# A change to a kernel

A Trainium2 kernel in Tile for eight cores. Each change is traced through the code before it is run; then its result is given, and at the end why.

## The inputs

From the reference program:

~~~python
kernel_name = 'mk_flamingo_gated_d1_seqx_r8_c1f298'
~~~

The reference program's inputs, by name, type and shape, before any split over the cores:

~~~text
x: bfloat16 [32, 64, 256]
ctx_2048: bfloat16 [32, 64, 256]
g_xattn: bfloat16 [1]
g_ffn: bfloat16 [1]
L0_xattn_Wq: bfloat16 [256, 256]
L0_xattn_bq: bfloat16 [256]
L0_xattn_Wkv: bfloat16 [256, 512]
L0_xattn_bkv: bfloat16 [512]
L0_xattn_Wp: bfloat16 [256, 256]
L0_xattn_bp: bfloat16 [256]
L0_ffn_router_weight: bfloat16 [8, 256]
L0_ffn_gate_up_proj: bfloat16 [8, 352, 256]
L0_ffn_down_proj: bfloat16 [8, 256, 176]
L0_ffn_sh_gate_w: bfloat16 [704, 256]
L0_ffn_sh_up_w: bfloat16 [704, 256]
L0_ffn_sh_down_w: bfloat16 [256, 704]
L0_ffn_shared_gate_w: bfloat16 [1, 256]
~~~

## The kernel

This version passes the check below.

~~~python
import numpy as np
import concourse.bass as bass
from concourse import mybir
from concourse.kernels.custom_comms.mesh import tile_mesh_allgather_device, tile_mesh_alltoall_device
AF = mybir.ActivationFunctionType
ALU = mybir.AluOpType
AX = mybir.AxisListType
ENG = mybir.EngineType
F32 = mybir.dt.float32
F16 = mybir.dt.float16
BF = mybir.dt.bfloat16
GROUPS = [list(range(8))]
CORE = ("core_a", "core_b", "hbm")
MAGIC = 12582912.0
NT = 16
LEAD = 7
def input_shard_spec():
    return {
        "L0_xattn_Wq": (None, CORE),
        "L0_xattn_bq": (CORE,),
    }
def kernel(tc, ins, outs):
    nc = tc.nc
    x = ins["x"][:, :, :].rearrange("b s d -> (b s) d")
    ctx = ins["ctx_2048"][:, :, :].rearrange("b s d -> (b s) d")
    out = outs[0][:, :, :].rearrange("b s d -> (b s) d")
    Wq, bq = ins["L0_xattn_Wq"], ins["L0_xattn_bq"]
    Wkv, bkv = ins["L0_xattn_Wkv"], ins["L0_xattn_bkv"]
    Wp, bp = ins["L0_xattn_Wp"], ins["L0_xattn_bp"]
    rw, gup, dwn = ins["L0_ffn_router_weight"], ins["L0_ffn_gate_up_proj"], ins["L0_ffn_down_proj"]
    sg, su, sd = ins["L0_ffn_sh_gate_w"], ins["L0_ffn_sh_up_w"], ins["L0_ffn_sh_down_w"]
    sgw = ins["L0_ffn_shared_gate_w"]
    pid = nc.partition_id()
    cst_np = np.zeros((128, 257), np.float32)
    cst_np[:, 0:128] = np.eye(128)
    for h in range(2):
        for d in range(16):
            cst_np[h * 16 + d, 128 + h * 32 + d] = 1.0
    cst_np[64:, 256] = 255.0
    cst_d = nc.inline_tensor(cst_np, name="cst_c")
    ind_np = np.zeros((9, 2176), np.float16)
    for f in range(2112):
        ind_np[min(f // 176, 8), f] = 1.0
    ind_d = nc.inline_tensor(ind_np, name="ind_c")
    dd = nc.dram_tensor("down_cols", [256, 2176], BF)
    with (
        tc.sbuf_pool(name="const", bufs=1) as cp,
        tc.sbuf_pool(name="work", bufs=2) as wp,
        tc.sbuf_pool(name="epool", bufs=11) as ep,
        tc.psum_pool(name="ps1", bufs=2) as ps1,
        tc.psum_pool(name="ps2", bufs=3) as ps2,
        tc.psum_pool(name="ps3", bufs=1) as ps3,
    ):
        ctxT = cp.tile([128, 2, 2048], BF, name="ctxT")
        xT = cp.tile([128, 2, 2048], BF, name="xT")
        sqT = cp.tile([128, 2, 2048], BF, name="sqT")
        wkv = cp.tile([128, 2, 64], BF, name="wkv")
        bkv_s = cp.tile([128, 64], BF, name="bkv_s")
        wq = cp.tile([128, 2, 32], BF, name="wq")
        cst = cp.tile([128, 257], F32, name="cst")
        bqb = cp.tile([128, 32], BF, name="bqb")
        gts = cp.tile([128, 2], BF, name="gts")
        bpb = cp.tile([128, 256], BF, name="bpb")
        wps = cp.tile([128, 2, 256], BF, name="wps")
        rws = cp.tile([9, 256], BF, name="rws")
        xown = cp.tile([128, 2, 256], BF, name="xown")
        wgT = cp.tile([128, 2, 2112], BF, name="wgT")
        wuT = cp.tile([128, 2, 2112], BF, name="wuT")
        dT = cp.tile([128, 17, 256], BF, name="dT")
        ind = cp.tile([9, 17, 128], F16, name="ind")
        ident = cst[:, 0:128]
        nc.vector.memset(bkv_s[:], 0.0)
        def tr(eng, dst, src, r0, r1):
            eng.dma_start_transpose(out=dst[:, :, r0:r1], in_=src[r0:r1, :])
        tbl = cp.tile([1, 1], F32, name="tbl")
        nc.vector.memset(tbl[:], 0.0)
        xh = cp.tile([128, 2, 256], BF, name="xh")
        tr(nc.sync, ctxT, ctx, 0, 512)
        with nc.allow_non_contiguous_dma(reason="column slices of the kv weights"):
            for p in range(2):
                nc.scalar.dma_start(
                    out=wkv[:, :, p * 32 : p * 32 + 32],
                    in_=Wkv[:, bass.ds(pid * 32 + p * 256, 32)].rearrange("(k p) n -> p k n", p=128),
                )
            nc.scalar.dma_start(
                out=bkv_s[0:1, :],
                in_=bkv[:].rearrange("(p n) -> p n", p=2)[:, bass.ds(pid * 32, 32)].unsqueeze(0),
            )
        nc.scalar.activation(tbl[:], tbl[:], AF.Sqrt)
        nc.gpsimd.dma_start(out=wq[:], in_=Wq[:, :].rearrange("(k p) n -> p k n", p=128))
        nc.gpsimd.dma_start(out=xh[:], in_=x[0:256, :].rearrange("(t p) d -> p t d", p=128))
        nc.gpsimd.dma_start(out=cst[:], in_=cst_d[:, :])
        nc.gpsimd.dma_start(out=bqb[:], in_=bq[:].partition_broadcast(128))
        tr(nc.sync, xT, x, 0, 256)
        tr(nc.sync, ctxT, ctx, 512, 1024)
        tr(nc.sync, ctxT, ctx, 1024, 1536)
        tr(nc.sync, ctxT, ctx, 1536, 2048)
        tr(nc.sync, xT, x, 256, 1024)
        tr(nc.sync, xT, x, 1024, 2048)
        nc.sync.dma_start(out=gts[:, 0:1], in_=ins["g_xattn"][:].partition_broadcast(128))
        nc.sync.dma_start(out=gts[:, 1:2], in_=ins["g_ffn"][:].partition_broadcast(128))
        nc.sync.dma_start(out=rws[0:8, :], in_=rw[:, :])
        nc.sync.dma_start(out=rws[8:9, :], in_=sgw[:, :])
        nc.sync.dma_start(out=ind[:], in_=ind_d[:, :].rearrange("e (c r) -> e c r", r=128))
        nc.sync.dma_start(out=bpb[:], in_=bp[:].partition_broadcast(128))
        nc.sync.dma_start(out=wps[:], in_=Wp[:, :].rearrange("(k p) n -> p k n", p=128))
        for g in range(2):
            nc.sync.dma_start(out=xown[:, g, :], in_=x[bass.ds(pid * 128 + g * 1024, 128), :])
        nc.sync.dma_start(
            out=dd[:, 0:1408].rearrange("h (e i) -> h e i", e=8), in_=dwn[:, :, :].rearrange("e h i -> h e i")
        )
        nc.sync.dma_start(out=dd[:, 1408:2112], in_=sd[:, :])
        nc.sync.dma_start(out=dd[:, 2112:2176], in_=sd[:, 0:64])
        for e in range(8):
            nc.sync.dma_start_transpose(out=wgT[:, :, e * 176 : (e + 1) * 176], in_=gup[e, 0:176, :])
            nc.sync.dma_start_transpose(out=wuT[:, :, e * 176 : (e + 1) * 176], in_=gup[e, 176:352, :])
        nc.sync.dma_start_transpose(out=wgT[:, :, 1408:2112], in_=sg[:, :])
        nc.sync.dma_start_transpose(out=wuT[:, :, 1408:2112], in_=su[:, :])
        nc.sync.dma_start_transpose(out=dT[:], in_=dd[:, :])
        zer = cp.tile([128, 512], BF, name="zer")
        nc.vector.memset(zer[:], 0.0)
        sel0 = cp.tile([128, 128], BF, name="sel0")
        nc.vector.memset(sel0[:], 0.0)
        nc.vector.memset(sel0[0:1, :], 1.0)
        ones32 = cp.tile([32, 128], F32, name="ones32")
        nc.vector.memset(ones32[:], 1.0)
        o256 = cp.tile([128, 128], BF, name="o256")
        nc.vector.memset(o256[:], 1.0 / 256.0)
        k1024 = cp.tile([128, 1], F16, name="k1024")
        nc.vector.memset(k1024[:], 1024.0)
        one16 = cp.tile([128, 1], BF, name="one16")
        nc.vector.memset(one16[:], 1.0 / 256.0)
        mhalf = cp.tile([128, NT], F32, name="mhalf")
        nc.vector.memset(mhalf[:], -0.5)
        Kn = cp.tile([128, NT, 2, 64], BF, name="Kn")
        Qn = cp.tile([128, NT, 2, 64], BF, name="Qn")
        nc.gpsimd.memset(Kn[:, :, :, 50:64], 0.0)
        nc.gpsimd.memset(Kn[:, :, :, 48:50], 1.0)
        nc.gpsimd.memset(Qn[:, :, :, 48:64], 0.0)
        Vst = cp.tile([128, NT, 128], F16, name="Vst")
        nc.gpsimd.memset(Vst[:, :, 64:128], 1.0)
        for h in range(2):
            nc.gpsimd.memset(Vst[:, :, h * 32 + 16 : h * 32 + 32], 0.0)
        identb = cp.tile([128, 128], BF, name="identb")
        bq4 = cp.tile([128, 32], F32, name="bq4")
        wc = cp.tile([128, 2, 32], F32, name="wc")
        wch = cp.tile([128, 2, 2, 33], BF, name="wch")
        cms = cp.tile([128, 32], F32, name="cms")
        nc.vector.memset(wch[:, 0, :, 32:33], 1.0 / 256.0)
        nc.vector.memset(wch[:, 1, :, 32:33], 0.0)
        KT = cp.tile([128, 2048], BF, name="KT")
        ks = cp.tile([128, NT, 64], F32, name="ks")
        rs = cp.tile([128, NT], F32, name="rs")
        qs = cp.tile([128, NT, 34], F32, name="qs")
        QT1 = cp.tile([128, 2048], BF, name="QT1")
        QT2 = cp.tile([128, 2048], BF, name="QT2")
        svc = cp.tile([128, 2], F32, name="svc")
        vof = cp.tile([128, 1], F32, name="vof")
        tg = cp.tile([128, 2], F32, name="tg")
        rwT = cp.tile([128, 2, 9], F32, name="rwT")
        osend = [cp.tile([128, 8, 18], F32, name=f"osend{g}") for g in range(2)]
        orecv = [cp.tile([128, 8, 18], F32, name=f"orecv{g}") for g in range(2)]
        def quant(src, dst, n, order, name, te):
            sh = [128, n, 2, 16]
            lo_at, hi2_at = (16, 32) if order == "k" else (32, 16)
            am, sc, ri = (cp.tile([128, n, 2], F32, name=f"{v}{name}") for v in ("am", "sc", "ri"))
            qi, qh = (cp.tile(sh, F32, name=f"{v}{name}") for v in ("qi", "qh"))
            nc.vector.tensor_reduce(am[:], src, AX.X, ALU.max, apply_absolute_value=True)
            yield
            nc.vector.tensor_scalar(sc[:], am[:], 1.0 / 127.0, 1e-8, ALU.mult, ALU.max)
            yield
            nc.vector.reciprocal(ri[:], sc[:])
            yield
            te.tensor_tensor(qi[:], src, ri[:].unsqueeze(3).to_broadcast(sh), ALU.mult)
            yield
            nc.vector.tensor_scalar(qi[:], qi[:], MAGIC, MAGIC + 127.0, ALU.add, ALU.min)
            yield
            nc.vector.tensor_scalar(qi[:], qi[:], MAGIC - 127.0, MAGIC, ALU.max, ALU.subtract)
            yield
            hi = dst[:, :, :, 0:16]
            scb = sc[:].unsqueeze(3).to_broadcast(sh)
            if te is nc.vector:
                nc.vector.tensor_tensor(hi, qi[:], scb, ALU.mult)
            te.tensor_tensor(qh[:], qi[:], scb, ALU.mult)
            yield
            if te is not nc.vector:
                nc.scalar.copy(hi, qh[:])
                yield
            te.tensor_tensor(dst[:, :, :, lo_at : lo_at + 16], qh[:], hi, ALU.subtract)
            nc.scalar.copy(dst[:, :, :, hi2_at : hi2_at + 16], hi)
            yield
        def run(*gens, steps=None):
            gens = list(gens)
            n = 0
            while gens and (steps is None or n < steps):
                for g in list(gens):
                    try:
                        next(g)
                    except StopIteration:
                        gens.remove(g)
                n += 1
        V = {}
        def k_proj(q):
            pool, tag = (ps1, "s1") if q < 2 else (ps2, "s2")
            kv = pool.tile([128, 4, 64], F32, tag=tag, name="kvp")
            for j in range(4):
                t = q * 4 + j
                for k in range(2):
                    nc.tensor.matmul(
                        kv[:, j, :], ctxT[:, k, t * 128 : (t + 1) * 128], wkv[:, k, :], start=(k == 0), stop=False
                    )
                nc.tensor.matmul(kv[:, j, :], sel0[:], bkv_s[:], start=False, stop=True)
            nc.scalar.copy(ks[:, q * 4 : q * 4 + 4, :], kv[:])
        def k_quant(q):
            src = ks[:, q * 4 : q * 4 + 4, 0:32].rearrange("p t (h d) -> p t h d", h=2)
            return quant(src, Kn[:, q * 4 : q * 4 + 4, :, :], 4, "k", f"k{q}", nc.vector)
        def k_trans(q):
            tp = ps2.tile([128, 512], BF, tag="s2", name="ktp")
            for j in range(4):
                nc.tensor.transpose(
                    tp[:, j * 128 : (j + 1) * 128], Kn[:, q * 4 + j, :, :].rearrange("p h c -> p (h c)"), identb[:]
                )
            nc.scalar.copy(KT[:, q * 512 : (q + 1) * 512], tp[:])
        def squares(t0, n):
            c = slice(t0 * 128, (t0 + n) * 128)
            if t0 == 2:
                nc.gpsimd.tensor_tensor(sqT[:, :, c], xT[:, :, c], xT[:, :, c], ALU.mult)
            else:
                nc.scalar.activation(sqT[:, :, c], xT[:, :, c], AF.Square)
        def q_proj(t0, n):
            qp = ps2.tile([128, n, 34], F32, tag="s2", name="qp")
            for j in range(n):
                c = slice((t0 + j) * 128, (t0 + j + 1) * 128)
                for k in range(2):
                    for s in range(2):
                        nc.tensor.matmul(
                            qp[:, j, 0:33],
                            xT[:, k, c],
                            wch[:, s, k, :],
                            start=(k == 0 and s == 0),
                            stop=(k == 1 and s == 1),
                        )
            for j in range(n):
                c = slice((t0 + j) * 128, (t0 + j + 1) * 128)
                for k in range(2):
                    nc.tensor.matmul(qp[:, j, 33:34], sqT[:, k, c], one16[:], start=(k == 0), stop=(k == 1))
            nc.scalar.copy(qs[:, t0 : t0 + n, :], qp[:])
        def q_norm(t0, n):
            te = nc.gpsimd
            sl = slice(t0, t0 + n)
            m2 = cp.tile([128, n], F32, name=f"m2{t0}")
            v = cp.tile([128, n], F32, name=f"v{t0}")
            mean = qs[:, sl, 32]
            te.tensor_tensor(m2[:], mean, mean, ALU.mult)
            te.tensor_tensor(v[:], qs[:, sl, 33], m2[:], ALU.subtract)
            te.tensor_scalar(v[:], v[:], 0.0, 1e-5, ALU.max, ALU.add)
            nc.scalar.activation(m2[:], v[:], AF.Sqrt)
            yield
            nc.vector.reciprocal(rs[:, sl], m2[:])
            q = cp.tile([128, n, 32], F32, name=f"qn{t0}")
            te.tensor_tensor(q[:], qs[:, sl, 0:32], rs[:, sl].unsqueeze(2).to_broadcast([128, n, 32]), ALU.mult)
            te.tensor_tensor(q[:], q[:], bq4[:].unsqueeze(1).to_broadcast([128, n, 32]), ALU.add)
            yield
            src = q[:].rearrange("p t (h d) -> p t h d", h=2)
            yield from quant(src, Qn[:, sl, :, :], n, "q", f"q{t0}", te)
        def q_stats():
            st = cp.tile([128, 2, 6], F32, name="qst")
            mv = cp.tile([128, 2, 2], F32, name="qmv")
            nc.vector.bn_stats(st[:, 0, :], xh[:, 0, :])
            yield
            nc.vector.bn_stats(st[:, 1, :], xh[:, 1, :])
            yield
            for j in range(2):
                nc.vector.bn_aggr(mv[:, j, :], st[:, j, :])
            yield
            ve = cp.tile([128, 2], F32, name="qve")
            nc.vector.tensor_scalar(ve[:], mv[:, :, 1], 1e-5, None, ALU.add)
            nc.gpsimd.tensor_tensor(rs[:, 0:2], ve[:], mhalf[:, 0:2], ALU.pow)
            yield
        def q_weights(cm):
            nc.vector.tensor_copy(cms[:], cm[:])
            yield
            nc.vector.tensor_tensor(wc[:], wq[:], cms[:].unsqueeze(1).to_broadcast([128, 2, 32]), ALU.subtract)
            yield
            nc.vector.tensor_scalar(wc[:], wc[:], 0.25, None, ALU.mult)
            yield
            nc.vector.tensor_copy(wch[:, 0, :, 0:32], wc[:])
            yield
            nc.vector.tensor_tensor(wch[:, 1, :, 0:32], wc[:], wch[:, 0, :, 0:32], ALU.subtract)
            yield
        def q_first():
            qp = ps2.tile([128, 2, 32], F32, tag="s2", name="qp0")
            for j in range(2):
                c = slice(j * 128, (j + 1) * 128)
                for k in range(2):
                    for w in range(2):
                        nc.tensor.matmul(
                            qp[:, j, :],
                            xT[:, k, c],
                            wch[:, w, k, 0:32],
                            start=(k == 0 and w == 0),
                            stop=(k == 1 and w == 1),
                        )
            q = cp.tile([128, 2, 32], F32, name="qn0")
            V["q0"] = (qp, q)
        def q_first_quant():
            qp, q = V["q0"]
            for j in range(2):
                nc.vector.scalar_tensor_tensor(q[:, j, :], qp[:, j, :], rs[:, j : j + 1], bq4[:], ALU.mult, ALU.add)
            yield
            src = q[:].rearrange("p t (h d) -> p t h d", h=2)
            yield from quant(src, Qn[:, 0:2, :, :], 2, "q", "q0", nc.vector)
        def q_trans(t0, n):
            tp = ps2.tile([128, n * 128], BF, tag="s2", name="qtp")
            for j in range(n):
                nc.tensor.transpose(
                    tp[:, j * 128 : (j + 1) * 128], Qn[:, t0 + j, :, :].rearrange("p h c -> p (h c)"), identb[:]
                )
            nc.scalar.copy(QT1[:, t0 * 128 : (t0 + n) * 128], tp[:])
        def v_scale(part):
            if part == 0:
                V["vam"] = vam = cp.tile([128, 32], F32, name="vam")
                nc.vector.tensor_reduce(
                    vam[:], ks[:, :, 32:64].rearrange("p t c -> p c t"), AX.X, ALU.max, apply_absolute_value=True
                )
                return
            vam = V["vam"]
            vp = ps3.tile([128, 512], F32, tag="acc", name="vp")
            nc.tensor.transpose(vp[0:32, 0:128], vam[:], ident)
            V["vp"] = vp
        def v_bcast(part):
            if part == 1:
                vp2 = ps3.tile([128, 512], F32, tag="acc", name="vp2")
                nc.tensor.matmul(vp2[:, 0:32], ones32[:], V["dg"][:], start=True, stop=True)
                nc.tensor.matmul(vp2[:, 32:33], cst[0:32, 128:256], V["sv"][:], start=True, stop=True)
                V["rvb"] = rvb = cp.tile([128, 33], F32, name="rvb")
                nc.scalar.copy(rvb[:], vp2[:, 0:33])
                return
            V["sv"] = sv = cp.tile([32, 1], F32, name="sv")
            nc.vector.tensor_reduce(sv[:], V["vp"][0:32, 0:128], AX.X, ALU.max)
            nc.vector.tensor_scalar(sv[:], sv[:], 1.0 / 127.0, 1e-8, ALU.mult, ALU.max)
            rv = cp.tile([32, 1], F32, name="rv")
            nc.vector.reciprocal(rv[:], sv[:])
            dg = cp.tile([32, 32], F32, name="dg")
            nc.vector.tensor_scalar(dg[:], cst[0:32, 0:32], rv[:], None, ALU.mult)
            V["dg"] = dg
        def v_scaled():
            rvb = V["rvb"]
            vq = cp.tile([128, NT, 32], F32, name="vq")
            nc.gpsimd.tensor_tensor(
                vq[:], ks[:, :, 32:64], rvb[:, 0:32].unsqueeze(1).to_broadcast([128, NT, 32]), ALU.mult
            )
            nc.gpsimd.tensor_tensor(svc[:, 0:1], rvb[:, 32:33], cst[:, 256:257], ALU.add)
            nc.gpsimd.tensor_scalar(svc[:, 1:2], rvb[:, 32:33], -1.0, 0.0, ALU.mult, ALU.add)
            V["vq"] = vq
        def v_round():
            vq = V["vq"]
            nc.vector.tensor_scalar(vq[:], vq[:], MAGIC, MAGIC + 127.0, ALU.add, ALU.min)
            for h in range(2):
                nc.vector.tensor_scalar(
                    Vst[:, :, h * 32 : h * 32 + 16],
                    vq[:, :, h * 16 : h * 16 + 16],
                    MAGIC - 127.0,
                    MAGIC,
                    ALU.max,
                    ALU.subtract,
                )
        def v_sum():
            vsp = ps3.tile([128, 512], F32, tag="acc", name="vsp")
            for t in range(NT):
                nc.tensor.matmul(vsp[:, 0:1], Vst[:, t, :], k1024[:], start=(t == 0), stop=(t == NT - 1))
            nc.scalar.activation(vof[:], vsp[:, 0:1], AF.Identity, scale=svc[:, 1:2])
        mp, nm, Et, Rt, acc, accs = {}, {}, {}, {}, {}, {}
        S1 = {}
        def scores(i):
            t, kc = i // 4, i % 4
            S1[i] = s = ps1.tile([128, 2, 512], F32, tag="s1", name="s1")
            for h in range(2):
                nc.tensor.matmul(
                    s[:, h, :],
                    QT1[64 * h : 64 * h + 64, t * 128 : (t + 1) * 128],
                    KT[64 * h : 64 * h + 64, kc * 512 : (kc + 1) * 512],
                    start=True,
                    stop=True,
                )
        def row_max(i):
            t, kc = i // 4, i % 4
            if kc == 0:
                mp[t] = wp.tile([128, 4, 2], F32, name="mp")
            nc.vector.tensor_reduce(mp[t][:, kc, :], S1[i][:], AX.X, ALU.max)
            if kc == 3:
                nm[t] = wp.tile([128, 2], F32, name="nm")
                nc.vector.tensor_reduce(nm[t][:], mp[t][:].rearrange("p k h -> p h k"), AX.X, ALU.max, negate=True)
        def neg_max(t):
            nc.gpsimd.tensor_copy(Qn[:, t, :, 48:49], nm[t][:].unsqueeze(2))
            nc.gpsimd.tensor_tensor(Qn[:, t, :, 49:50], nm[t][:].unsqueeze(2), Qn[:, t, :, 48:49], ALU.subtract)
        def q2_trans(t):
            pool, tag = (ps3, "acc") if t < 15 else (ps1, "s1")
            tp = pool.tile([128, 128], BF, tag=tag, name="q2p")
            nc.tensor.transpose(tp[:], Qn[:, t, :, :].rearrange("p h c -> p (h c)"), identb[:])
            nc.scalar.copy(QT2[:, t * 128 : (t + 1) * 128], tp[:])
        def scores_t(j):
            tj, kj = j // 4, j % 4
            Et[j] = ep.tile([128, 2, 4, 128], F16, name="E")
            s2 = [ps2.tile([128, 4, 128], F32, tag="s2", name="s2") for _ in range(2)]
            for a in range(4):
                kt = kj * 4 + a
                for h in range(2):
                    nc.tensor.matmul(
                        s2[h][:, a, :],
                        KT[64 * h : 64 * h + 64, kt * 128 : (kt + 1) * 128],
                        QT2[64 * h : 64 * h + 64, tj * 128 : (tj + 1) * 128],
                        start=True,
                        stop=True,
                    )
            for h in range(2):
                nc.scalar.activation(Et[j][:, h, :, :], s2[h][:], AF.Exp)
            Rt[j] = ep.tile([128, 2, 4, 128], F16, name="R")
            eng = nc.vector if j >= 57 else nc.gpsimd
            eng.tensor_scalar(
                Rt[j][:].rearrange("p h a q -> p (h a q)"),
                Et[j][:].rearrange("p h a q -> p (h a q)"),
                255.0,
                1024.0,
                ALU.mult,
                ALU.add,
            )
        def values(js):
            for j in js:
                tj, kj = j // 4, j % 4
                if kj == 0:
                    acc[tj] = ps3.tile([128, 128], F32, tag="acc", name="acc")
                for a in range(4):
                    kt = kj * 4 + a
                    for m in range(4):
                        src = (Rt if m < 2 else Et)[j][:, m % 2, a, :]
                        nc.tensor.matmul(
                            acc[tj][32 * m : 32 * m + 32, :],
                            Vst[:, kt, 32 * m : 32 * m + 32],
                            src,
                            start=(kt == 0),
                            stop=(kt == NT - 1),
                            skip_group_check=True,
                        )
        def drain(t):
            accs[t] = wp.tile([128, 128], F32, name="accs")
            if t < 12:
                nc.scalar.activation(accs[t][:], acc[t][:], AF.Identity, bias=vof[:], scale=svc[:, 0:1])
            else:
                nc.vector.tensor_scalar(accs[t][:], acc[t][:], svc[:, 0:1], vof[:], ALU.mult, ALU.add)
        def out_trans(t):
            pool, tag = (ps3, "acc") if t < 12 else (ps1, "s1")
            op = pool.tile([128, 128], F32, tag=tag, name="op")
            nc.tensor.transpose(op[:], accs[t][:], ident)
            accs[t] = op
        def out_send(t):
            op4 = accs[t][:].rearrange("p (g c) -> p g c", c=32)
            o = osend[t // 8]
            copy = nc.scalar.copy if t < 12 else nc.vector.tensor_copy
            copy(o[:, t % 8, 0:16].bitcast(BF).rearrange("p (h d) -> p h d", h=2), op4[:, 0:2, 0:16])
            copy(o[:, t % 8, 16:18], op4[:, 2:4, 0])
        def exchange(g):
            tile_mesh_alltoall_device(tc, orecv[g][:], osend[g][:], replica_groups=GROUPS)
        F = [{}, {}]
        def fps(g):
            return ps1 if g == 0 else ps2
        def ftag(g):
            return "s1" if g == 0 else "s2"
        def warm(n):
            w = ps1.tile([128, 512], F32, tag="s1", name="warm")
            for _ in range(n):
                nc.tensor.matmul(w[:], zer[:, 0:128], zer[:], start=True, stop=True)
        def f_bias(g):
            F[g]["xb"] = xb = cp.tile([128, 256], F32, name=f"xb{g}")
            nc.vector.scalar_tensor_tensor(xb[:], bpb[:], tg[:, 0:1], xown[:, g, :], ALU.mult, ALU.add)
        def f_onorm(g):
            rz = wp.tile([128, 8, 2], F32, name="rz")
            F[g]["on"] = on = wp.tile([128, 8, 32], BF, name="on")
            nc.vector.reciprocal(rz[:], orecv[g][:, :, 16:18])
            nc.vector.tensor_tensor(
                on[:].rearrange("p r (h d) -> p r h d", h=2),
                orecv[g][:, :, 0:16].bitcast(BF).rearrange("p r (h d) -> p r h d", h=2),
                rz[:].unsqueeze(3).to_broadcast([128, 8, 2, 16]),
                ALU.mult,
            )
        def f_proj(g):
            on = F[g]["on"]
            tp = ps2.tile([128, 2, 128], BF, tag="s2", name="otp")
            for k in range(2):
                nc.tensor.transpose(tp[:, k, :], on[:].rearrange("p r c -> p (r c)")[:, k * 128 : (k + 1) * 128], identb[:])
            oT = wp.tile([128, 2, 128], BF, name="oT")
            (nc.scalar.copy if g == 0 else nc.vector.tensor_copy)(oT[:], tp[:])
            F[g]["oT"] = oT
        def f_wp(g):
            oT = F[g]["oT"]
            y = ps2.tile([128, 256], F32, tag="s2", name="y")
            for k in range(2):
                nc.tensor.matmul(y[:], oT[:, k, :], wps[:, k, :], start=(k == 0), stop=(k == 1))
            if g == 0:
                ys = cp.tile([128, 256], F32, name="ys")
                nc.scalar.copy(ys[:], y[:])
                y = ys
            F[g]["y"] = y
        def f_resid(g):
            F[g]["x1"] = x1 = cp.tile([128, 256], F32, name=f"x1{g}")
            nc.vector.scalar_tensor_tensor(x1[:], F[g]["y"][:], tg[:, 0:1], F[g]["xb"][:], ALU.mult, ALU.add)
            st2 = wp.tile([128, 6], F32, name="st2")
            F[g]["mv2"] = mv2 = wp.tile([128, 2], F32, name="mv2")
            nc.vector.bn_stats(st2[:], x1[:])
            nc.vector.bn_aggr(mv2[:], st2[:])
            F[g]["rstd"] = rstd = wp.tile([128, 1], F32, name="rstd")
            ve = wp.tile([128, 1], F32, name="ve")
            nc.vector.tensor_scalar(ve[:], mv2[:, 1:2], 1e-5, None, ALU.add)
            nc.gpsimd.tensor_tensor(rstd[:], ve[:], mhalf[:, 0:1], ALU.pow)
        def f_norm(g):
            F[g]["xcb"] = xcb = wp.tile([128, 256], BF, name="xcb")
            F[g]["xc"] = xc = wp.tile([128, 256], F32, name="xc")
            for o in (xcb, xc):
                nc.vector.tensor_scalar(o[:], F[g]["x1"][:], F[g]["mv2"][:, 0:1], F[g]["rstd"][:], ALU.subtract, ALU.mult)
        def f_xt(g):
            xb = ps2.tile([128, 2, 128], BF, tag="s2", name="xbp")
            for k in range(2):
                nc.tensor.transpose(xb[:, k, :], F[g]["xcb"][:, k * 128 : (k + 1) * 128], identb[:])
            F[g]["xnT"] = xnT = cp.tile([128, 2, 128], BF, name=f"xnT{g}")
            nc.scalar.copy(xnT[:], xb[:])
        def f_xft(g):
            xp = ps2.tile([128, 2, 128], F32, tag="s2", name="xp")
            for k in range(2):
                nc.tensor.transpose(xp[:, k, :], F[g]["xc"][:, k * 128 : (k + 1) * 128], ident)
            F[g]["xf"] = xf = wp.tile([128, 2, 128], F32, name="xf")
            (nc.scalar.copy if g == 0 else nc.vector.tensor_copy)(xf[:], xp[:])
        def f_route(g):
            xf = F[g]["xf"]
            lg = fps(g).tile([128, 9], F32, tag=ftag(g), name="lg")
            for k in range(2):
                nc.tensor.matmul(lg[:], xf[:, k, :], rwT[:, k, :], start=(k == 0), stop=(k == 1))
            F[g]["ls"] = ls = wp.tile([128, 9], F32, name="ls")
            nc.vector.tensor_copy(ls[:], lg[:])
            F[g]["m8"] = m8 = wp.tile([128, 8], F32, name="m8")
            nc.vector.max(m8[:], ls[:, 0:8])
            td2 = wp.tile([128, 2], F32, name="td2")
            nc.vector.tensor_tensor(td2[:, 0:1], m8[:, 0:1], m8[:, 1:2], ALU.subtract)
            nc.vector.tensor_copy(td2[:, 1:2], ls[:, 8:9])
            F[g]["td2"] = td2
        def f_tanh(g):
            td2 = F[g]["td2"]
            F[g]["th"] = th = wp.tile([128, 2], F32, name="th")
            nc.scalar.activation(th[:], td2[:], AF.Tanh, scale=0.5)
        def f_combine(g):
            ls, m8, th = F[g]["ls"], F[g]["m8"], F[g]["th"]
            u2 = wp.tile([128, 1], F32, name="u2")
            nc.vector.tensor_scalar(u2[:], th[:, 0:1], -0.5, 0.5, ALU.mult, ALU.add)
            F[g]["cb"] = cb = cp.tile([128, 9], F32, name=f"cb{g}")
            c2 = wp.tile([128, 8], F32, name="c2")
            nc.vector.tensor_scalar(cb[:, 0:8], ls[:, 0:8], m8[:, 1:2], u2[:], ALU.is_ge, ALU.mult)
            nc.vector.tensor_scalar(c2[:], ls[:, 0:8], m8[:, 0:1], th[:, 0:1], ALU.is_ge, ALU.mult)
            nc.vector.tensor_tensor(cb[:, 0:8], cb[:, 0:8], c2[:], ALU.add)
            nc.vector.tensor_scalar(cb[:, 8:9], th[:, 1:2], 0.5, 0.5, ALU.mult, ALU.add)
        def chunks(b):
            return range(4 * b, min(4 * b + 4, 17))
        def rows(c):
            return 128 if c < 16 else 64
        def f_cbt(g):
            tp = fps(g).tile([9, 128], F32, tag=ftag(g), name="cbp")
            nc.tensor.transpose(tp[:], F[g]["cb"][:], ident)
            F[g]["cbT"] = cbT = cp.tile([9, 128], F16, name=f"cbT{g}")
            nc.vector.tensor_copy(cbT[:], tp[:])
            F[g]["cbS"] = cp.tile([128, 17, 128], F16, name="cbS")
        def f_cbs(g, b, copy):
            p = fps(g).tile([128, 4, 128], F32, tag=ftag(g), name="cbb")
            cs = chunks(b)
            pr = rows(cs[0])
            for i, c in enumerate(cs):
                nc.tensor.matmul(p[0:pr, i, :], ind[:, c, 0:pr], F[g]["cbT"][:], start=True, stop=True)
            copy(F[g]["cbS"][0:pr, cs[0] : cs[-1] + 1, :], p[0:pr, 0 : len(cs), :])
        def f_gates(g, b):
            if g == 0 and b == 2:
                G = [ps2.tile([128, 4, 128], F32, tag="s2", name="G2") for _ in range(2)]
            else:
                G2 = ps1.tile([128, 2, 4, 128], F32, tag="s1", name="G")
                G = [G2[:, u, :, :] for u in range(2)]
            F[g]["G", b] = G
            for i, c in enumerate(chunks(b)):
                pr = rows(c)
                for u, w in ((0, wgT), (1, wuT)):
                    for k in range(2):
                        nc.tensor.matmul(
                            G[u][0:pr, i, :],
                            w[:, k, c * 128 : c * 128 + pr],
                            F[g]["xnT"][:, k, :],
                            start=(k == 0),
                            stop=(k == 1),
                        )
        def f_act(g, b):
            G, cs = F[g]["G", b], chunks(b)
            n, pr = len(cs), rows(cs[0])
            sl = wp.tile([128, 4, 128], F32, name="sl")
            nc.scalar.activation(sl[0:pr, 0:n, :], G[0][0:pr, 0:n, :], AF.Silu)
            F[g]["h1", b] = h1 = cp.tile([128, 4, 128], BF, name=f"h1{b}")
            nc.vector.tensor_tensor(h1[0:pr, 0:n, :], sl[0:pr, 0:n, :], G[1][0:pr, 0:n, :], ALU.mult)
        def f_comb(g, b):
            cs = chunks(b)
            n, pr = len(cs), rows(cs[0])
            F[g]["hT", b] = hT = cp.tile([128, 4, 128], BF, name=f"hT{b}")
            nc.vector.tensor_tensor(
                hT[0:pr, 0:n, :], F[g]["h1", b][0:pr, 0:n, :], F[g]["cbS"][0:pr, cs[0] : cs[-1] + 1, :], ALU.mult
            )
        def f_down(g, b):
            if b == 0:
                F[g]["z"] = ps3.tile([128, 256], F32, tag="acc", name="z")
            for i, c in enumerate(chunks(b)):
                pr = rows(c)
                nc.tensor.matmul(
                    F[g]["z"][:], F[g]["hT", b][0:pr, i, :], dT[0:pr, c, :], start=(c == 0), stop=(c == 16)
                )
        def f_out(g):
            F[g]["fo"] = fo = cp.tile([128, 256], BF, name=f"fo{g}")
            nc.vector.scalar_tensor_tensor(fo[:], F[g]["z"][:], tg[:, 1:2], F[g]["x1"][:], ALU.mult, ALU.add)
        def f_store(g):
            fa = cp.tile([128, 8, 256], BF, name=f"fa{g}")
            tile_mesh_allgather_device(tc, fa[:], F[g]["fo"][:], "R p f -> S p R f", replica_groups=GROUPS)
            nc.sync.dma_start(
                out=out[g * 1024 : (g + 1) * 1024, :].rearrange("(r p) d -> p r d", p=128), in_=fa[:]
            )
        with tc.manual_schedule(engines={ENG.PE, ENG.Activation, ENG.DVE, ENG.Pool}):
            wz = ps2.tile([128, 512], F32, tag="s2", name="wz")
            for _ in range(8):
                nc.tensor.matmul(wz[:], zer[:, 0:128], zer[:], start=True, stop=True)
            cm = ps3.tile([128, 32], F32, tag="acc", name="cm")
            for k in range(2):
                nc.tensor.matmul(cm[:], o256[:], wq[:, k, :], start=(k == 0), stop=(k == 1))
            run(q_weights(cm), q_stats())
            nc.gpsimd.tensor_copy(identb[:], ident)
            nc.vector.tensor_scalar(bq4[:], bqb[:], 0.25, None, ALU.mult)
            kq = [k_quant(q) for q in range(4)]
            k_proj(0)
            q_first()
            k_proj(1)
            k_proj(2)
            qq0 = q_first_quant()
            run(kq[0], steps=2)
            run(kq[0], qq0)
            k_trans(0)
            q_trans(0, 2)
            k_proj(3)
            scores(0)
            squares(2, 6)
            run(kq[1], kq[2])
            k_trans(1)
            scores(1)
            k_trans(2)
            q_proj(2, 6)
            row_max(0)
            run(kq[3], steps=5)
            qq1 = q_norm(2, 6)
            run(qq1, steps=1)
            row_max(1)
            scores(2)
            run(kq[3])
            k_trans(3)
            squares(8, 8)
            run(qq1, steps=1)
            row_max(2)
            scores(3)
            run(qq1, steps=4)
            q_proj(8, 8)
            qq2 = q_norm(8, 8)
            run(qq2, steps=1)
            nc.scalar.activation(tg[:], gts[:], AF.Tanh)
            row_max(3)
            pv_at, drain_at, op_at = {}, {}, {}
            for t in range(NT):
                p = {13: 65, 14: 67, 15: 69}.get(t, 4 * t + 15)
                pv_at[p] = [4 * t, 4 * t + 1]
                pv_at[p + 1] = [4 * t + 2, 4 * t + 3]
                drain_at[p + 1] = t
                op_at[{12: 65, 13: 67, 14: 69, 15: 71}.get(t, p + 3)] = t
            pv_at[69], pv_at[70], pv_at[71] = [60], [61], [62, 63]
            drain_at[71] = drain_at.pop(70)
            q2_at = {4 * t + 5: t for t in range(NT)}
            for i in range(4, 72):
                if i < 64:
                    scores(i)
                if i >= 4 and i % 4 == 0 and (i - 4) // 4 < NT:
                    neg_max((i - 4) // 4)
                if i < 64:
                    row_max(i)
                if i == 4:
                    run(qq1, steps=3)
                    v_scale(0)
                    run(qq2, steps=1)
                if i == 5:
                    run(qq1)
                if i == 6:
                    v_scale(1)
                    v_bcast(0)
                if i == 7:
                    q_trans(2, 2)
                    v_bcast(1)
                    v_scaled()
                if i == 8:
                    run(qq2, steps=4)
                if i == 9:
                    v_round()
                if i == 10:
                    run(qq2, steps=3)
                if i == 11:
                    v_sum()
                if i == 12:
                    run(qq2)
                if i == 13:
                    q_trans(4, 4)
                if i in (22, 30, 38, 46):
                    q_trans(8 + (i - 22) // 4, 2)
                if i == 64:
                    rp = ps2.tile([128, 2, 16], BF, tag="s2", name="rp")
                    for k in range(2):
                        nc.tensor.transpose(rp[:, k, 0:9], rws[:, k * 128 : (k + 1) * 128], identb[0:9, 0:9])
                    nc.vector.tensor_copy(rwT[:], rp[:, :, 0:9])
                if 0 <= i - LEAD < 64:
                    scores_t(i - LEAD)
                if i in pv_at:
                    values(pv_at[i])
                if i in drain_at:
                    drain(drain_at[i])
                if i in q2_at:
                    q2_trans(q2_at[i])
                if i in op_at:
                    out_trans(op_at[i])
                    out_send(op_at[i])
                    if op_at[i] % 8 == 7:
                        exchange(op_at[i] // 8)
                if i == 53:
                    f_onorm(0)
                if i == 55:
                    f_proj(0)
                    f_bias(0)
                if i == 56:
                    f_wp(0)
                if i == 57:
                    f_resid(0)
                if i == 60:
                    f_norm(0)
                if i == 62:
                    f_xt(0)
                    f_xft(0)
                if i == 64:
                    f_bias(1)
                    f_route(0)
                if i == 66:
                    f_tanh(0)
                    f_combine(0)
                if i == 68:
                    f_cbt(0)
                if i in (69, 70):
                    for b in range(0, 3) if i == 69 else range(3, 5):
                        f_cbs(0, b, nc.vector.tensor_copy)
                if i == 70:
                    f_gates(0, 0)
            f_gates(0, 1)
            f_gates(0, 2)
            f_act(0, 0)
            f_comb(0, 0)
            f_gates(0, 3)
            f_act(0, 1)
            f_comb(0, 1)
            f_gates(0, 4)
            f_act(0, 2)
            f_comb(0, 2)
            f_down(0, 0)
            f_down(0, 1)
            f_act(0, 3)
            f_comb(0, 3)
            f_onorm(1)
            f_proj(1)
            f_act(0, 4)
            f_comb(0, 4)
            f_down(0, 2)
            f_wp(1)
            f_down(0, 3)
            f_resid(1)
            f_down(0, 4)
            f_out(0)
            f_store(0)
            f_norm(1)
            warm(3)
            f_xt(1)
            f_xft(1)
            f_gates(1, 0)
            f_route(1)
            f_gates(1, 1)
            f_act(1, 0)
            f_tanh(1)
            f_combine(1)
            f_act(1, 1)
            f_cbt(1)
            f_gates(1, 2)
            f_act(1, 2)
            f_cbs(1, 0, nc.scalar.copy)
            f_cbs(1, 1, nc.scalar.copy)
            f_comb(1, 0)
            f_gates(1, 3)
            f_comb(1, 1)
            f_act(1, 3)
            f_cbs(1, 2, nc.scalar.copy)
            f_down(1, 0)
            f_comb(1, 2)
            f_gates(1, 4)
            f_act(1, 4)
            f_cbs(1, 3, nc.scalar.copy)
            f_cbs(1, 4, nc.scalar.copy)
            f_down(1, 1)
            f_comb(1, 3)
            f_down(1, 2)
            f_comb(1, 4)
            f_down(1, 3)
            f_down(1, 4)
            f_out(1)
            f_store(1)
~~~

## The check

Each version is built for the chip and then run in the instruction-level simulator with its race detector on. The run must end, and the outputs must be finite and agree with the reference within bounds. A version can fail by a data race, a semaphore race, a deadlock, NaN or inf, wrong values, a read of memory that it has not written, or a refusal by the build. The simulator fills memory that was never written with NaN and refuses most reads of bytes that still belong to an earlier tile. Tile gives a tile its slot at its first write; tiles of one tag take their slots in the order in which the code first writes them, while other ready work may be reordered; a deadlock over slots is found when the kernel is built.

## Change 1, to the kernel above

~~~diff
--- before.py
+++ after.py
@@ -395,14 +395,17 @@
             nc.gpsimd.tensor_copy(Qn[:, t, :, 48:49], nm[t][:].unsqueeze(2))
             nc.gpsimd.tensor_tensor(Qn[:, t, :, 49:50], nm[t][:].unsqueeze(2), Qn[:, t, :, 48:49], ALU.subtract)
         def q2_trans(t):
-            pool, tag = (ps3, "acc") if t < 15 else (ps1, "s1")
-            tp = pool.tile([128, 128], BF, tag=tag, name="q2p")
+            tp = ps3.tile([128, 128], BF, tag="acc", name="q2p")
             nc.tensor.transpose(tp[:], Qn[:, t, :, :].rearrange("p h c -> p (h c)"), identb[:])
             nc.scalar.copy(QT2[:, t * 128 : (t + 1) * 128], tp[:])
         def scores_t(j):
             tj, kj = j // 4, j % 4
             Et[j] = ep.tile([128, 2, 4, 128], F16, name="E")
-            s2 = [ps2.tile([128, 4, 128], F32, tag="s2", name="s2") for _ in range(2)]
+            if j >= 58 and j % 2 == 0:
+                s1 = ps1.tile([128, 2, 4, 128], F32, tag="s1", name="s1t")
+                s2 = [s1[:, h, :, :] for h in range(2)]
+            else:
+                s2 = [ps2.tile([128, 4, 128], F32, tag="s2", name="s2") for _ in range(2)]
             for a in range(4):
                 kt = kj * 4 + a
                 for h in range(2):
@@ -414,7 +417,7 @@
                         stop=True,
                     )
             for h in range(2):
-                nc.scalar.activation(Et[j][:, h, :, :], s2[h][:], AF.Exp)
+                nc.scalar.activation(Et[j][:, h, :, :], s2[h] if j >= 58 and j % 2 == 0 else s2[h][:], AF.Exp)
             Rt[j] = ep.tile([128, 2, 4, 128], F16, name="R")
             eng = nc.vector if j >= 57 else nc.gpsimd
             eng.tensor_scalar(
@@ -449,7 +452,7 @@
             else:
                 nc.vector.tensor_scalar(accs[t][:], acc[t][:], svc[:, 0:1], vof[:], ALU.mult, ALU.add)
         def out_trans(t):
-            pool, tag = (ps3, "acc") if t < 12 else (ps1, "s1")
+            pool, tag = (ps3, "acc") if t < 12 else (ps2, "s2")
             op = pool.tile([128, 128], F32, tag=tag, name="op")
             nc.tensor.transpose(op[:], accs[t][:], ident)
             accs[t] = op
@@ -567,20 +570,24 @@
             nc.vector.tensor_copy(cbT[:], tp[:])
             F[g]["cbS"] = cp.tile([128, 17, 128], F16, name="cbS")
         def f_cbs(g, b, copy):
-            p = fps(g).tile([128, 4, 128], F32, tag=ftag(g), name="cbb")
+            p = ps2.tile([128, 4, 128], F32, tag="s2", name="cbb")
             cs = chunks(b)
             pr = rows(cs[0])
             for i, c in enumerate(cs):
                 nc.tensor.matmul(p[0:pr, i, :], ind[:, c, 0:pr], F[g]["cbT"][:], start=True, stop=True)
             copy(F[g]["cbS"][0:pr, cs[0] : cs[-1] + 1, :], p[0:pr, 0 : len(cs), :])
-        def f_gates(g, b):
+        def f_gates(g, b, n=4):
             if g == 0 and b == 2:
                 G = [ps2.tile([128, 4, 128], F32, tag="s2", name="G2") for _ in range(2)]
             else:
                 G2 = ps1.tile([128, 2, 4, 128], F32, tag="s1", name="G")
                 G = [G2[:, u, :, :] for u in range(2)]
             F[g]["G", b] = G
-            for i, c in enumerate(chunks(b)):
+            f_gates2(g, b, chunks(b)[:n])
+        def f_gates2(g, b, cs):
+            G = F[g]["G", b]
+            for c in cs:
+                i = c - 4 * b
                 pr = rows(c)
                 for u, w in ((0, wgT), (1, wuT)):
                     for k in range(2):
@@ -670,15 +677,13 @@
             row_max(3)
             pv_at, drain_at, op_at = {}, {}, {}
             for t in range(NT):
-                p = {13: 65, 14: 67, 15: 69}.get(t, 4 * t + 15)
+                p = {13: 66, 14: 68, 15: 70}.get(t, 4 * t + 15)
                 pv_at[p] = [4 * t, 4 * t + 1]
                 pv_at[p + 1] = [4 * t + 2, 4 * t + 3]
                 drain_at[p + 1] = t
-                op_at[{12: 65, 13: 67, 14: 69, 15: 71}.get(t, p + 3)] = t
-            pv_at[69], pv_at[70], pv_at[71] = [60], [61], [62, 63]
-            drain_at[71] = drain_at.pop(70)
+                op_at[{12: 66, 13: 68, 14: 70, 15: 72}.get(t, p + 3)] = t
             q2_at = {4 * t + 5: t for t in range(NT)}
-            for i in range(4, 72):
+            for i in range(4, 70):
                 if i < 64:
                     scores(i)
                 if i >= 4 and i % 4 == 0 and (i - 4) // 4 < NT:
@@ -712,11 +717,11 @@
                     q_trans(4, 4)
                 if i in (22, 30, 38, 46):
                     q_trans(8 + (i - 22) // 4, 2)
-                if i == 64:
+                if i == 14:
                     rp = ps2.tile([128, 2, 16], BF, tag="s2", name="rp")
                     for k in range(2):
                         nc.tensor.transpose(rp[:, k, 0:9], rws[:, k * 128 : (k + 1) * 128], identb[0:9, 0:9])
-                    nc.vector.tensor_copy(rwT[:], rp[:, :, 0:9])
+                    nc.scalar.copy(rwT[:], rp[:, :, 0:9])
                 if 0 <= i - LEAD < 64:
                     scores_t(i - LEAD)
                 if i in pv_at:
@@ -752,28 +757,39 @@
                     f_combine(0)
                 if i == 68:
                     f_cbt(0)
-                if i in (69, 70):
-                    for b in range(0, 3) if i == 69 else range(3, 5):
-                        f_cbs(0, b, nc.vector.tensor_copy)
-                if i == 70:
-                    f_gates(0, 0)
+            scores_t(63)
+            out_trans(14)
+            out_send(14)
+            values([60])
+            values([61])
+            f_gates(0, 0)
+            values([62, 63])
+            drain(15)
+            f_cbs(0, 0, nc.scalar.copy)
+            out_trans(15)
+            out_send(15)
+            exchange(1)
+            f_act(0, 0)
             f_gates(0, 1)
+            f_cbs(0, 1, nc.vector.tensor_copy)
             f_gates(0, 2)
-            f_act(0, 0)
             f_comb(0, 0)
+            f_act(0, 1)
             f_gates(0, 3)
-            f_act(0, 1)
             f_comb(0, 1)
+            f_act(0, 2)
+            f_cbs(0, 2, nc.vector.tensor_copy)
             f_gates(0, 4)
-            f_act(0, 2)
+            f_cbs(0, 3, nc.scalar.copy)
             f_comb(0, 2)
             f_down(0, 0)
             f_down(0, 1)
             f_act(0, 3)
+            f_cbs(0, 4, nc.scalar.copy)
             f_comb(0, 3)
             f_onorm(1)
+            f_act(0, 4)
             f_proj(1)
-            f_act(0, 4)
             f_comb(0, 4)
             f_down(0, 2)
             f_wp(1)
@@ -786,30 +802,31 @@
             warm(3)
             f_xt(1)
             f_xft(1)
-            f_gates(1, 0)
+            f_gates(1, 0, 2)
             f_route(1)
-            f_gates(1, 1)
+            f_gates2(1, 0, [2, 3])
             f_act(1, 0)
             f_tanh(1)
+            f_gates(1, 1)
+            f_act(1, 1)
             f_combine(1)
-            f_act(1, 1)
+            f_gates(1, 2)
             f_cbt(1)
-            f_gates(1, 2)
             f_act(1, 2)
+            f_gates(1, 3)
             f_cbs(1, 0, nc.scalar.copy)
-            f_cbs(1, 1, nc.scalar.copy)
+            f_cbs(1, 1, nc.vector.tensor_copy)
             f_comb(1, 0)
-            f_gates(1, 3)
+            f_act(1, 3)
+            f_gates(1, 4)
+            f_cbs(1, 2, nc.scalar.copy)
             f_comb(1, 1)
-            f_act(1, 3)
-            f_cbs(1, 2, nc.scalar.copy)
             f_down(1, 0)
-            f_comb(1, 2)
-            f_gates(1, 4)
             f_act(1, 4)
             f_cbs(1, 3, nc.scalar.copy)
+            f_comb(1, 2)
+            f_down(1, 1)
             f_cbs(1, 4, nc.scalar.copy)
-            f_down(1, 1)
             f_comb(1, 3)
             f_down(1, 2)
             f_comb(1, 4)
~~~

### Trace

1. The hunks in order.
 - `q2_trans`: t=15 moves from `s1` to `acc` (ps3, 1 slot).
 - `scores_t`: even j from 58 writes one two-bank `s1` tile. Odd j keeps two `s2` tiles. The `Exp` operand is adapted.
 - `out_trans`: t>=12 moves from `s1` to `s2`.
 - `f_cbs`: always `s2`. `f_gates` gains `n` and is split into `f_gates2`.
 - Schedule tables: t=13..15 shift to 66/68/70, `out_trans` to 66/68/70/72, and the loop ends at 69.
 - `rp`: from i=64 to i=14, copied by ScalarE.
 - Tail g=0: the steps for j=63, t=14, t=15 and `exchange(1)` are written by hand, and `f_cbs` is spread out.
 - Tail g=1: `f_gates(1, 0)` is split around `f_route(1)`, and the rest is reordered.

2. PSUM space. `s1` is [128,2,512] F32, 4 KiB or 2 banks, times 2 slots: 4 banks. `s2` is 1 bank times 3, `acc` 1 bank. The total is 8. The new `s1t` is 2*4*128*4 = 4096 bytes, so the tag does not grow. `op` (512 bytes) and `cbb` (2 KiB) fit one bank. No SBUF tile is added.

3. `acc` with one slot. `values` for t=12 runs at i=63 and 64, and `drain(12)` at 64. `q2_trans(15)` runs at i=65 (`q2_at` gives 4*15+5), with its ScalarE copy directly behind. `acc[13]` is written first at i=66. Does anything else hold the slot at 65? `out_trans(11)` is at 4*11+18 = 62 and is read by `out_send(11)` in that iteration. Then 66/67 fill t=13, drained at 67; 68/69 fill t=14, drained at 69. `values([60])` opens `acc[15]` only after the loop. `z` is opened by `f_down(0, 0)`, after `drain(15)`. No cycle.

4. QT2 for t=15. `neg_max(15)` is at i=64, `q2_trans(15)` at 65, and the first reader `scores_t(60)` at i=67. The bytes are written first.

5. Coverage by hand. In the loop: pv 63 = [48,49], 64 = [50,51], 66 = [52,53], 67 = [54,55], 68 = [56,57], 69 = [58,59]. Entries at 70 and 71 are never reached. Is anything lost? The tail has `values([60])`, `values([61])`, `values([62, 63])`, `drain(15)`. `scores_t` reaches j=62 at i=69, and `scores_t(63)` follows. `op_at` 66 and 68 send t=12 and 13; 14 and 15 are explicit. `exchange(1)` is called once, by hand, since `op_at[72]` lies outside the loop. No group is missed or doubled, and all eight columns of `osend[1]` are written before the exchange.

6. E and R rings, 11 slots each. `scores_t(j)` needs `values(j-11)` finished. j=59 at i=66 needs 48 (63). j=60 needs 49 (63). j=61 at i=68 needs 50 (64). j=62 at i=69 needs 51 (64). j=63 needs 52 (66). Each release is emitted earlier, so the later `values` do not block ScalarE.

7. `accs`, 2 slots. `drain(14)` at 69 needs `out_trans(12)`, at 66. `drain(15)` needs `out_trans(13)`, at 68. `drain(13)` at 67 needs `accs[11]`, transposed at 62. Closed.

8. `scores_t` on `s1`. `s2 = [s1[:, h, :, :] for h in range(2)]` gives [128,4,128] views, and `s2[h][:, a, :]` remains valid. The operands start at partition 64*h, so h=0 and h=1 use different row tiles. The Trainium skill's PSUM page warns that different row tiles writing one bank collide. Here each h is 2048 bytes, so each view has its own bank and the warning is not met. ScalarE reads bank h after that bank's last matmul through the tile dependency.

9. `s1` order near the end: `lg` (64), `s1t` 58 (65), `s1t` 60 (67), `cbp` (68), `s1t` 62 (69), G(0,0), G(0,1), G(0,3), G(0,4). Each consumer stands immediately behind its writer up to 62. G(0,3) needs G(0,0) free: `f_act(0, 0)` is before `f_gates(0, 1)`. G(0,4) needs G(0,1): `f_act(0, 1)` precedes `f_gates(0, 3)`. Closed.

10. `s2` order in the tail: two for j=63, `op` 14, `cbb` 0, `op` 15, `cbb` 1, two `G2`, `cbb` 2, `cbb` 3, `cbb` 4, `otp`, `y`. Could `cbb` 2 be stuck with `G2` held? `f_act(0, 2)` is emitted before `f_cbs(0, 2)`, and one slot is free anyway. The two `G2` tiles need at most earlier `cbb` and `op` tiles, whose copies are already emitted. `y` of g=1 is held to `f_resid(1)`, with only `f_down` between.

11. `f_gates2`. `chunks(b)[:n]` on a range works: range(0,4)[:2] is 0,1, and range(16,17)[:4] is 16. `i = c - 4 * b` gives 0 for c=16, b=4. For g=1, b=0, the later `[2, 3]` fills i=2,3 before `f_act(1, 0)`. Does a later `start` spoil columns 0,1? The PSUM page of the Trainium skill says `first_mm` clears bits and not data, and those groups are already finished. `lg` sits in an `s2` bank.

12. cbS before comb. g=0: cbs 0 and cbs 1 precede comb 0 and comb 1. cbs 2 and cbs 3 both come before comb 2; cbs 4 comes before comb 3. g=1: cbs 0,1 then comb 0; cbs 2 then comb 1; cbs 3 then comb 2; cbs 4 then comb 3, then comb 4. Each down follows its comb. The single `cbS` slot is first rewritten by `f_cbs(1, 0, ...)`, after `f_comb(0, 4)`. `h1{b}` and `hT{b}` of g=1 follow comb and down of g=0. Chunk 16 writes and reads 64 rows only.

13. g=1 `s1`: `warm`, then G 0 to 4, with `f_act(1, b)` before `f_gates(1, b+1)` every time. `f_combine(1)` follows `f_tanh(1)`, and `f_cbt(1)` follows it. `f_out(0)` releases `z` before `f_down(1, 0)`.

14. `rp` at i=14. Sources: `rws` rows 0:8 and 8:9 by two DMAs with no compute dependence, and `identb` copied early on. The transposes write 9 bf16 at offsets 0 and 32 bytes. The transpose pairing rule zeroes only element 9, which `rp[:, :, 0:9]` does not read. The second transpose starts at element 16. ScalarE may read PSUM and write F32 SBUF. `rwT` is read first by `f_route(0)` at 64. Its `s2` tile is released before `scores_t(7)`.

15. Engine cycle through the exchange? `f_onorm(1)` on VectorE waits for `orecv[1]`. The exchange needs only `osend[1]`, whose copies come earlier on VectorE. ScalarE's `f_act(0, 0)` needs G(0,0), emitted ahead. The collective order stays exchange 0, exchange 1, gather 0, gather 1. The inside of the mesh helpers is not printed, and their call order is unaltered.

16. Weighing. No fault was found. The riskiest new access is the paired `s1t` tile shared with the gate tiles in a two-slot tag. It is closed by the bank-per-h view and by `f_act(0, 0)` and `f_act(0, 1)` being placed ahead of the third and fourth gate tiles. The one-slot `acc` use by `q2_trans(15)` is closed by `drain(12)` at 64 and `values` at 66. The forecast is a pass.

Verdict before the run: it passes the check (chance of passing: 91 in 100).

### Result

The version passed the check.

## Why change 1 passed

A near version deadlocked:

~~~text
concourse.bass_interp.DeadlockException: Deadlock detected!
Tile cbb_3309 (needed by I-3310, InstMatmult from kernel.py::577) is waiting for a slot of tag 's1' of pool 'ps1' (bufs=2); all of that tag's slots are held by G_3275, G_3304.
If the tiles on a line above must be live at the same time, raise bufs= for their tag or give some of them another tag.
Core 0, ins I-3311, InstMatmult from kernel.py::577 deadlocked waiting for instruction I-3310, InstMatmult from kernel.py::577 to start in instruction I-3311
Core 0, ins I-3312, InstMatmult from kernel.py::577 deadlocked waiting for instruction I-3311, InstMatmult from kernel.py::577 to start in instruction I-3312
[cut]
~~~

From that version to this one:

~~~diff
--- before.py
+++ after.py
@@ -571,5 +571,5 @@
             F[g]["cbS"] = cp.tile([128, 17, 128], F16, name="cbS")
         def f_cbs(g, b, copy):
-            p = fps(g).tile([128, 4, 128], F32, tag=ftag(g), name="cbb")
+            p = ps2.tile([128, 4, 128], F32, tag="s2", name="cbb")
             cs = chunks(b)
             pr = rows(cs[0])
@@ -772,12 +772,12 @@
             f_act(0, 0)
             f_gates(0, 1)
+            f_cbs(0, 1, nc.vector.tensor_copy)
             f_gates(0, 2)
-            f_cbs(0, 1, nc.vector.tensor_copy)
             f_comb(0, 0)
             f_act(0, 1)
             f_gates(0, 3)
-            f_cbs(0, 2, nc.vector.tensor_copy)
             f_comb(0, 1)
             f_act(0, 2)
+            f_cbs(0, 2, nc.vector.tensor_copy)
             f_gates(0, 4)
             f_cbs(0, 3, nc.scalar.copy)
~~~

The easiest place to break is the tail for g=0, where gate tiles and `cbb` tiles alternate. The deciding rule comes from the message: a tile waits until its tag has a free slot, and `s1` has two.

In the near version `fps(0)` put `cbb` in `s1`. There `f_gates(0, 3)`, `f_gates(0, 4)` and `f_cbs(0, 3, nc.scalar.copy)` stood before `f_act(0, 3)` and `f_act(0, 4)`, the readers that free the two gate tiles. The third tile found both slots held. So G_3275 and G_3304 are the gate tiles of b=3 and b=4, and cbb_3309 is the `cbb` of b=3: those of b=0, 1 and 2 each come where at most one gate tile in `s1` still waits for its reader. The last gate tile has one chunk, so 1·2·2 = 4 matmuls, which fits the short gap from 3304 to 3309.

`p = ps2.tile([128, 4, 128], F32, tag="s2", name="cbb")` removes that wait. In `s2`, with three slots, the pair `G2` is read by `f_act(0, 2)` ahead of `f_cbs(0, 2, nc.vector.tensor_copy)`, and each `cbb` is copied out inside its own `f_cbs`. The two moved `f_cbs` calls alone would leave `f_cbs(0, 3)` behind both gate tiles, so the pool line is what matters (not run separately).

The kernel before the change kept `cbb` in `s1` safely, because all five `f_cbs(0, b, ...)` calls came before `f_gates(0, 0)`.

The trace in hindsight. The forecast was right. Steps 9 and 10 decided it: step 9 lists the `s1` tail without any `cbb`, and step 10 walks the `s2` order with two `G2` tiles and each `cbb`. Recounted against the code, one clause is false. Step 15 says that the copies into `osend[1]` come earlier on VectorE, but `copy = nc.scalar.copy if t < 12 else nc.vector.tensor_copy` puts those of t=8 to 11 on ScalarE. They are issued by i=62, ahead of `exchange(1)`, so the step's conclusion stands.

Step 16 ranked the shared `s1t` and the `acc` use by `q2_trans(15)` as riskiest and did not name the pool of `cbb`, whose old choice is what deadlocks. Its closing lines still hold. Step 15 left the inside of the mesh helpers open as not printed; the pass settles that for the simulator only. The bank-per-`h` argument of step 8 was not tried on a chip.

To carry over. When small PSUM tiles are interleaved with gate tiles whose readers come later in the schedule, list the tiles of each tag in first-write order and check that a reader freeing a slot is issued before every tile beyond `bufs`.
